# A change to a kernel

A Trainium2 kernel in Tile for eight cores. Each change is traced through the code before it is run; then its result is given, and at the end why.

## The inputs

From the reference program:

~~~python
kernel_name = 'mk_prb_d2_jaxref_r4_c83c49'
~~~

The reference program's inputs, by name, type and shape, before any split over the cores:

~~~text
L0_attn_x: bfloat16 [4, 2048, 256]
L0_attn_Wa: bfloat16 [256, 256]
L0_attn_Wx: bfloat16 [256, 256]
L0_attn_ba: bfloat16 [256]
L0_attn_bx: bfloat16 [256]
L0_attn_Lam: bfloat16 [256]
L0_ffn_Wq: bfloat16 [256, 1024]
L0_ffn_bq: bfloat16 [1024]
L0_ffn_Wk: bfloat16 [256, 1024]
L0_ffn_bk: bfloat16 [1024]
L0_ffn_Wv: bfloat16 [256, 1024]
L0_ffn_bv: bfloat16 [1024]
L0_ffn_Wr: bfloat16 [256, 16]
L0_ffn_br: bfloat16 [16]
L0_ffn_Wo: bfloat16 [256, 256]
L0_ffn_bo: bfloat16 [256]
L1_attn_W_q: bfloat16 [256, 256]
L1_attn_b_q: bfloat16 [256]
L1_attn_W_k: bfloat16 [256, 256]
L1_attn_b_k: bfloat16 [256]
L1_attn_W_v: bfloat16 [256, 256]
L1_attn_b_v: bfloat16 [256]
L1_attn_W_o: bfloat16 [256, 256]
L1_attn_b_o: bfloat16 [256]
L1_ffn_W_r: bfloat16 [256, 256]
L1_ffn_W_k: bfloat16 [256, 256]
L1_ffn_W_v: bfloat16 [256, 256]
L1_ffn_mu_r: bfloat16 [256]
L1_ffn_mu_k: bfloat16 [256]
~~~

## The kernel

This version passes the check below. Parts that the changes do not touch are left out, as marked.

~~~python
import math
from contextlib import ExitStack
import numpy as np
from concourse import bass, mybir
from concourse.masks import make_identity
F32 = mybir.dt.float32
BF = mybir.dt.bfloat16
I32 = mybir.dt.int32
U32 = mybir.dt.uint32
AF = mybir.ActivationFunctionType
OP = mybir.AluOpType
ds = bass.ds
LN8 = math.log(8.0)
def input_shard_spec():
    return {
        "L0_attn_x": (("core_a", "core_b"), None, None),
        "L0_attn_Wa": (None, "hbm"),
        "L0_attn_Wx": (None, "hbm"),
        "L0_attn_ba": ("hbm",),
        "L0_attn_bx": ("hbm",),
        "L0_attn_Lam": ("hbm",),
    }
SUM_MAX = 1e25
N_SUMS = 32 + 128
def kernel(tc, ins, outs):
    nc = tc.nc
    pid = nc.partition_id()
    masks = mask_tensors(nc)
    ins = {k: v[tuple(slice(None) for _ in v.shape)] for k, v in ins.items()}
    unsafe = emit(tc, ins, outs[0], pid, masks, False)
    with tc.If(unsafe > 0):
        emit(tc, ins, outs[0], pid, masks, True)
def mask_tensors(nc):
    mask_np = np.zeros((2, 128, 64), np.float32)
    jj_, cc_ = np.meshgrid(np.arange(64), np.arange(64), indexing="ij")
    for p_ in range(2):
        mask_np[p_, :64] = jj_ <= cc_
        mask_np[p_, 64:] = (jj_ <= cc_) if p_ == 1 else (jj_ < cc_)
    me_np = np.zeros((128, 2), np.float32)
    for e_ in range(2):
        me_np[:, e_] = np.where((np.arange(128) // 16) % 2 == e_, 0.25, 0.0)
    far_np = np.zeros((2, 128, 2, 2, 64), np.float32)
    q_, k_ = np.meshgrid(np.arange(128), np.arange(128), indexing="ij")
    for p_ in range(2):
        for b_ in range(2):
            seen = (k_ < q_) | ((k_ == q_) & (b_ <= p_))
            far_np[p_, :, :, b_, :] = np.where(seen, 0.0, -1e30).reshape(128, 2, 64)
    mask_d = nc.inline_tensor(mask_np)
    me_d = nc.inline_tensor(me_np)
    far_d = nc.inline_tensor(far_np.reshape(2, 128, 256))
    return mask_d, me_d, far_d
def emit(tc, ins, out, pid, masks, safe):
    nc = tc.nc
    V, S, G, PE = nc.vector, nc.scalar, nc.gpsimd, nc.tensor
    mask_d, me_d, far_d = masks
    par = pid % 2
    b2 = (pid // 2) * 2
    partner = b2 + (1 - par)
    with ExitStack() as es:
        cp = es.enter_context(tc.sbuf_pool(name="const", bufs=1))
        ap_ = es.enter_context(tc.sbuf_pool(name="act", bufs=1))
        wp = es.enter_context(tc.sbuf_pool(name="work", bufs=2))
        pp = es.enter_context(tc.psum_pool(name="ps", bufs=1))
        s_es = ExitStack()
        es.callback(s_es.close)
        s_pool = [s_es.enter_context(tc.psum_pool(name="psS0", bufs=3)), 0,
                  s_es.enter_context(tc.sbuf_pool(name="pP0", bufs=1))]
        def psS():
            return s_pool[0].tile([128, 2, 512], F32, name="S", tag="S", bufs=3)
        def psS1():
            return s_pool[0].tile([128, 3, 512], F32, name="S1", tag="S1", bufs=2)
        def tileP():
            if s_pool[1]:
                return s_pool[2].tile([128, 3, 512], BF, name="P1", tag="P1", bufs=2 if safe else 6)
            return s_pool[2].tile([128, 2, 512], BF, name="P", tag="P", bufs=5 if safe else 9)
        def switch_spool():
            s_es.close()
            s_pool[1] = 1
            s_pool[0] = s_es.enter_context(tc.psum_pool(name="psS1", bufs=2, reuse_waits="tile"))
            s_pool[2] = s_es.enter_context(tc.sbuf_pool(name="pP1", bufs=1, reuse_waits="tile"))
        def psA():
            return pp.tile([128, 512], F32, name="acc", tag="acc", bufs=1)
        def psM(shape=(128, 512), dt=F32):
            return pp.tile(list(shape), dt, name="m", tag="m", bufs=1)
        ET = mybir.EngineType
        ms = ExitStack()
        es.callback(ms.close)
        ms.enter_context(tc.manual_schedule(engines={ET.PE, ET.Activation, ET.DVE}))
        PB = 7
        x_all = ap_.tile([128, 2, 8, 256], BF, name="x_all")
# ... lines 91 to 94 left out
        identf = cp.tile([128, 128], F32, name="identf")
        make_identity(nc, identf[:])
        ident = cp.tile([128, 128], BF, name="ident")
        V.tensor_copy(ident[:], identf[:])
        ones = cp.tile([128, 128], BF, name="ones")
        G.memset(ones[:], 1.0)
        onesf = cp.tile([128, 128], F32, name="onesf")
        G.memset(onesf[:], 1.0)
        quarter = cp.tile([128, 1], F32, name="quarter")
        G.memset(quarter[:], 0.25)
        wz = wp.tile([128, 512], BF, name="wz", tag="ts0", bufs=3)
# ... lines 106 to 109 left out
        eps = cp.tile([128, 1], F32, name="eps")
        G.memset(eps[:], 1e-5)
        rsum = cp.tile([128, N_SUMS], F32, name="rsum")
        dum = cp.tile([128, 1], F32, name="dum")
        S.activation(dum[:], eps[:], AF.Sqrt)
        hl8 = cp.tile([128, 1], F32, name="hl8")
        G.memset(hl8[:], -0.5 * LN8)
        def load(eng, name, shape, src, dt=BF):
            t = cp.tile(shape, dt, name="c_" + name)
            eng.dma_start(out=t[:], in_=src)
            return t
# ... lines 121 to 125 left out
        rgc = cp.tile([128, 3], BF, name="rgc")
# ... lines 127 to 130 left out
        Wqkv = ap_.tile([128, 3, 2, 1024], BF, name="Wqkv", tag="ev")
# ... lines 132 to 137 left out
        b3 = ap_.tile([1, 3, 1024], BF, name="b3", tag="t6")
# ... lines 139 to 149 left out
        c1b = cp.tile([128, 5, 2], BF, name="c1b")
# ... lines 151 to 154 left out
        me = load(G, "me", [128, 2], me_d[:, :], F32)
        if safe:
            far = load(G, "far", [128, 256], far_d[ds(par, 1), :, :].rearrange("o p c -> p (o c)"), F32)
        def newton_rstd(var, n):
            v = wp.tile([128, n], F32, name="nr_v", tag="nr_v%d" % n)
            G.tensor_scalar(v[:], var, 1e-5, None, OP.add)
            ti = wp.tile([128, n], I32, name="nr_t", tag="nr_t%d" % n)
            V.tensor_scalar(ti[:], v[:].bitcast(I32), 1, None, OP.logical_shift_right)
            y = wp.tile([128, n], F32, name="nr_y", tag="nr_y%d" % n)
            V.tensor_scalar(y[:].bitcast(I32), ti[:], -1.0, 1597463007.0, OP.mult, OP.add)
            G.tensor_scalar(v[:], v[:], -0.5, None, OP.mult)
            a = wp.tile([128, n], F32, name="nr_a", tag="nr_a%d" % n)
# ... lines 167 to 172 left out
        ab = cp.tile([128, 3], F32, name="ab")
        am = cp.tile([128, 1], F32, name="am")
        wrf = cp.tile([128, 2, 16], F32, name="wrf")
        G.tensor_copy(wrf[:], Wr[:])
        G.tensor_scalar(ab[:], rgc[:], 0.5, None, OP.mult)
        xnT = ap_.tile([128, 2, 2, 1024], BF, name="xnT", tag="t_xnT")
        xn = ap_.tile([128, 2, 8, 256], BF, name="xn", tag="t_xn")
        mv = cp.tile([128, 2, 8, 2], F32, name="mv")
        ssq = cp.tile([128, 5, 2], F32, name="ssq")
        junk = wp.tile([128, 256], BF, name="junk", tag="ts2", bufs=3)
# ... lines 183 to 186 left out
        for n in range(8):
            for t in range(2):
                if (t, n) not in on_act:
                    st = wp.tile([128, 6], F32, name="bn", tag="bn", bufs=4)
# ... lines 191 to 193 left out
        m2 = cp.tile([128, 5], F32, name="m2")
# ... lines 195 to 199 left out
        sd = cp.tile([128, 16], F32, name="sd")
        S.activation(sd[:].rearrange("p (t n) -> p t n", t=2), mv[:, :, :, 1], AF.Sqrt, bias=eps[:])
        rs = cp.tile([128, 16], F32, name="rs")
        V.reciprocal(rs[:], sd[:])
        nmr = cp.tile([128, 16], F32, name="nmr")
# ... lines 205 to 208 left out
        for t in range(2):
            for n0 in (0, 4):
                for n in range(n0, n0 + 4):
                    j = t * 8 + n
                    if n in (1, 4, 6):
                        S.activation(xn[:, t, n, :], x_all[:, t, n, :], AF.Identity, bias=nmr[:, j:j + 1],
                                     scale=rs[:, j:j + 1])
                    else:
                        V.tensor_scalar(xn[:, t, n, :], x_all[:, t, n, :], mv[:, t, n, 0:1], rs[:, j:j + 1],
                                        OP.subtract, OP.mult)
        S.activation(am[:], ab[:, 2:3], AF.Tanh)
        for t in range(2):
            for n0 in (0, 4):
                tp = s_pool[0].tile([128, 2, 4, 128], BF, name="tpS", tag="S", bufs=3)
# ... lines 223 to 230 left out
                if n0 == 0:
                    S.copy(dst, tp[:])
                else:
                    V.tensor_copy(dst, tp[:])
        tha = ap_.tile([128, 2, 1024], F32, name="tha", tag="b8a")
        thu = ap_.tile([128, 2, 2, 1024], BF, name="thu", tag="b8d")
        sqbt = ap_.tile([128, 2, 2048], BF, name="sqbt", tag="b8e")
        thx, u = thu[:, 0], thu[:, 1]
        sq, bt = sqbt[:, 0, :], sqbt[:, 1, :]
        atat = ap_.tile([128, 2, 2048], F32, name="atat", tag="b16")
        at, at2 = atat[:, 0, :], atat[:, 1, :]
        def gate(W, o, bi, t):
            ps = psS()
            for h in range(2):
                for k in range(2):
                    PE.matmul(ps[:, h, :], lhsT=W[:, k, :], rhs=xnT[:, k, t, h * 512:(h + 1) * 512],
                              start=(k == 0), stop=(k == 1))
            S.activation(o[:, t, :], ps[:].rearrange("p a b -> p (a b)"), AF.Tanh, bias=ab[:, bi:bi + 1], scale=0.5)
        G.tensor_scalar(am[:], am[:], 0.5, 0.5, OP.mult, OP.add)
        G.tensor_scalar(am[:], am[:], 1.0, None, OP.min)
        xm = cp.tile([128, 2], F32, name="xm")
        V.tensor_copy(xm[:], xm_ps[:, 0:2])
# ... lines 253 to 255 left out
        rt = cp.tile([1, 64], F32, name="rt")
# ... lines 257 to 260 left out
        idx = cp.tile([1, 8], U32, name="idx")
        V.max_index(idx[:], l8, lg)
        V.tensor_scalar(rt[:, 24:25], l8[:, 0:1], -1.0, None, OP.mult)
        e16 = cp.tile([1, 16], F32, name="e16")
# ... lines 265 to 267 left out
        Wqs = cp.tile([128, 2, 4, 64], BF, name="Wqs")
        Wks = cp.tile([128, 2, 4, 64], BF, name="Wks")
        Wvs = cp.tile([128, 2, 4, 64], BF, name="Wvs")
        bsr = cp.tile([1, 3, 4, 64], BF, name="bsr")
# ... lines 272 to 302 left out
        gb = cp.tile([128, 12], F32, name="gb")
# ... lines 304 to 306 left out
        g2 = cp.tile([128, 2], F32, name="g2")
# ... lines 308 to 310 left out
        bvg = cp.tile([128, 2], BF, name="bvg")
        V.tensor_tensor(bvg[:], bsel[:, 2, :], gall[:, 4:6], OP.mult)
        c1 = cp.tile([128, 5, 2], F32, name="c1")
        G.tensor_copy(c1[:], c1b[:])
        QT = ap_.tile([128, 2, 1024], BF, name="QT")
        KT = ap_.tile([128, 2, 2048], BF, name="KT")
        V0 = ap_.tile([128, 16, 256], BF, name="V0")
        def projQ(pr, hlist=(0, 1)):
            for h in hlist:
                ps = psM()
                for k in range(2):
                    PE.matmul(ps[:], lhsT=Wqs[:, k, 2 * pr:2 * pr + 2, :].rearrange("p a b -> p (a b)"),
                              rhs=xnT[:, k, ds(par, 1), h * 512:(h + 1) * 512], start=(k == 0), stop=(k == 1))
                V.tensor_scalar(QT[:, pr, h * 512:(h + 1) * 512], ps[:], bsel[:, 0, pr:pr + 1], g2[:, pr:pr + 1],
                                OP.add, OP.mult)
        def projK(pr, q, ps=None):
            ps = psM() if ps is None else ps
            for k in range(2):
                PE.matmul(ps[:], lhsT=Wks[:, k, 2 * pr:2 * pr + 2, :].rearrange("p a b -> p (a b)"),
                          rhs=xnT[:, k, q // 2, (q % 2) * 512:(q % 2 + 1) * 512], start=(k == 0), stop=(k == 1))
            V.tensor_scalar(KT[:, pr, q * 512:(q + 1) * 512], ps[:], bsel[:, 1, pr:pr + 1], None, OP.add)
        def projV(kt0):
            ps = psM((128, 2, 256))
            for q in range(2):
                kt = kt0 + q
                for k in range(2):
                    PE.matmul(ps[:, q, :], lhsT=xnT[:, k, kt // 8, (kt % 8) * 128:(kt % 8 + 1) * 128],
                              rhs=Wvs[:, k, :, :].rearrange("p a b -> p (a b)"), start=(k == 0), stop=(k == 1))
            V.tensor_copy(V0[:, kt0:kt0 + 2, :], ps[:])
# ... lines 340 to 362 left out
        wide("V", 0, 0)
        V.tensor_scalar(at_tv, tha[:], 1.0, am[:], OP.min, OP.mult)
        G.tensor_tensor(at2, at, at, OP.mult)
        for t in range(2):
# ... lines 367 to 369 left out
        yt = ap_.tile([128, 2048], BF, name="yt", tag="t6")
        yown = ap_.tile([128, 1024], BF, name="yown")
        yrec = ap_.tile([128, 1024], BF, name="yrec")
        ytv = yt[:].rearrange("p (i two) -> p two i", two=2)
        RG = [list(range(8))]
        def bcast(ev, mine, rep):
            with tc.collective(replica_groups=RG, shared_outs=[ev], sems=1) as cc:
                (recv,) = cc.sems
                cc.remote_dma_broadcast_einops(ev, mine, remote_sem=recv, repeat=rep)
                cc.wait_inc(recv, 16, acquire=[ev])
        L = {}
        def rg_sqrt():
            S.activation(sq, at2, AF.Sqrt, bias=quarter[:], scale=-0.25)
            for _ in range(4):
                if lo:
                    pop("lo", lo)
        def rg_bt(t):
            sl = slice(t * 1024, (t + 1) * 1024)
            V.tensor_tensor(bt[:, sl], sq[:, sl], u.rearrange("p t i -> p (t i)")[:, sl], OP.mult)
        def rg_scan(q):
            sl = slice(q * 512, (q + 1) * 512)
            V.tensor_tensor_scan(yt[:, sl], at[:, sl], bt[:, sl], 0.0 if q == 0 else yt[:, q * 512 - 1:q * 512],
                                 OP.mult, OP.add)
        def rg_send():
            ysend = ap_.tile([128, 1024], BF, name="ysend", tag="b8a")
            V.tensor_copy(ysend[:], ytv[:, ds(1 - par, 1), :].rearrange("p o i -> p (o i)"))
            G.tensor_copy(yown[:], ytv[:, ds(par, 1), :].rearrange("p o i -> p (o i)"))
            yev = ap_.tile([128, 8, 1024], BF, name="yev", tag="ev", bufs=1)
            bcast(yev[:], ysend[:], "R p f -> S p R f")
            L["V1"] = ap_.tile([128, 16, 8, 64], BF, name="V1", tag="b16")
            G.memset(L["V1"][:, :, :, 16:48], 0.0)
            G.memset(L["V1"][:, :, :, 16:33:16], 1.0)
            G.tensor_copy(yrec[:], yev[:, ds(partner, 1), :].rearrange("p o i -> p (o i)"))
        crow = cp.tile([128, 256], BF, name="crow")
        crow1 = cp.tile([1, 256], BF, name="crow1")
        FT = [cp.tile([128, 2, 256], BF, name="FT%d" % i) for i in range(3)]
        WrT, WkT, WvT = FT
        def prep_rows():
            ps = psM()
            for pr in range(2):
                PE.matmul(ps[:, 0:256], lhsT=bvg[:, pr:pr + 1].broadcast_to([128, 128]), rhs=Wo[:, pr, :],
                          start=(pr == 0), stop=False, skip_group_check=True)
            PE.matmul(ps[:, 0:256], lhsT=ones[0:1, 0:128], rhs=bo[:], start=False, stop=True, skip_group_check=True)
            for k in range(2):
                PE.matmul(ps[0:1, 256:512], lhsT=c1b[:, 2, k:k + 1], rhs=W1o[:, k, :], start=(k == 0),
                          stop=(k == 1), skip_group_check=True)
            V.tensor_copy(crow[:], ps[:, 0:256])
            V.tensor_tensor(crow1[:], ps[0:1, 256:512], b1o[:], OP.add)
        def prep_w(wi):
            W, WT = (Fr, Fk, Fv)[wi], FT[wi]
            tp = psM((128, 2, 2, 128), BF)
            for dblk in range(2):
                for cblk in range(2):
                    PE.transpose(tp[:, cblk, dblk, :], W[:, dblk, cblk * 128:(cblk + 1) * 128], ident[:])
            V.tensor_scalar(WT[:].rearrange("p k (d c) -> p k d c", d=2), tp[:], 0.5 if wi == 2 else 1.0, None,
                            OP.mult)
        rexp = []
        for e in range(2):
            r_ = cp.tile([128, 4, 4, 32], BF, name="rexp%d" % e)
            G.memset(r_[:], 0.0)
            rexp.append(r_)
        def pB(i0):
            require("prep")
            X = psM((128, 2, 256))
            for q_ in range(2):
                i = i0 + q_
                for h, y_ in enumerate((yown, yrec)):
                    PE.matmul(X[:, q_, 128 * h:128 * h + 128], lhsT=y_[:, i * 128:(i + 1) * 128], rhs=ident[:],
                              start=True, stop=True, skip_group_check=True)
            for h, o in enumerate((par, 1 - par)):
                xh = L["x1"][:, i0:i0 + 2, ds(o * 128, 128)]
                V.tensor_tensor(xh, X[:, :, 128 * h:128 * h + 128], xh, OP.add)
        def base():
            for i0 in (0, 2, 4, 6):
                G.tensor_tensor(L["x1"][:, i0:i0 + 2, :],
                                x_all[:, ds(par, 1), i0:i0 + 2, :].rearrange("p o n c -> p (o n) c"),
                                crow[:, None, :].broadcast_to([128, 2, 256]), OP.add)
            for i0 in (0, 2):
                bg(lo, 9000 if i0 == 0 else 0, lambda i0=i0: pB(i0), ("b", 0))
        def alloc_l1():
            last["lo"] = clock[0]
            L["x1"] = ap_.tile([128, 8, 256], F32, name="x1", tag="b8d")
            L["xn1T"] = ap_.tile([128, 2, 16, 2, 64], BF, name="xn1T", tag="t_xnT")
            L["ppad"] = ap_.tile([128, 2, 1025], BF, name="ppad", tag="b8e")
            G.memset(L["ppad"][:, :, 0:1], 0.0)
            L["K1T"] = ap_.tile([128, 2, 2048], BF, name="K1T", tag="t_xn")
            L["Q1T"] = ap_.tile([128, 2, 2, 1024], BF, name="Q1T", tag="b8a")
# ... lines 457 to 461 left out
        def bg(lst, delay, fn, tag=None, slot=0):
            if not lst:
                for nm, q in queues:
                    if q is lst:
                        last[nm] = max(last.get(nm, -1e9), clock[0])
            lst.append((delay, fn, tag, slot))
        def pop(nm, q):
            fn = q.pop(0)[1]
            last[nm] = clock[0]
            fn()
        def run_bg(slot):
            for nm, q in queues[:3 + phase[0]]:
                if q and clock[0] >= last.get(nm, -1e9) + q[0][0] and q[0][3] in (slot, 2):
                    pop(nm, q)
                    return True
            return False
        def keep_warm():
            PE.matmul(psM()[:], lhsT=ident[:], rhs=W1q[:].rearrange("p a b -> p (a b)"), start=True,
                      stop=True)
        def require(tag):
            if tag is None:
                return
            for nm, q in queues:
                while any(t[2] == tag for t in q):
                    pop(nm, q)
        def flush(q):
            while q:
                q.pop(0)[1]()
        OnTs = {}
        pend = []
        def drain(k, most=99):
            while len(pend) > k and most > 0:
                pend.pop(0)()
                most -= 1
        def minus_rows(mr, nq, nh):
            w = 128 // nh
            pad = wp.tile([128, 4, nh, w], BF, name="pad", tag="pad", bufs=1)
            V.memset(pad[:], 0.0)
            V.tensor_scalar(mr[:], mr[:], -1.0, None, OP.mult)
            V.tensor_copy(pad[:, 0:nq, :, 0], mr[:])
            V.tensor_tensor(pad[:, 0:nq, :, 1], mr[:], pad[:, 0:nq, :, 0], OP.subtract)
            tp = psM((128, 4, 128), BF)
            for qt in range(nq):
                PE.transpose(tp[:, qt, :], pad[:, qt, :, :].rearrange("p a b -> p (a b)"), ident[:])
            nm = wp.tile([128, 512], BF, name="nm", tag="nm", bufs=1)
            V.tensor_copy(nm[:, 0:128 * nq], tp[:, 0:nq, :].rearrange("p a b -> p (a b)"))
            return nm
        def units0(c, pr):
            st = {}
            if pr == 0:
                OnTs[c] = wp.tile([128, 2, 512], BF, name="OnT", tag="OnT")
            OnT = OnTs[c]
            def row_max():
                mx = wp.tile([128, 4, 2, 2], F32, name="mx", tag="mx", bufs=1)
                for qt in range(4):
                    for hh in range(2):
                        for a in range(2):
                            s = psS()
                            q0 = c * 512 + qt * 128
                            for h in range(2):
                                PE.matmul(s[:, h, :], lhsT=QT[64 * hh:64 * hh + 64, pr, q0:q0 + 128],
                                          rhs=KT[64 * hh:64 * hh + 64, pr, (2 * a + h) * 512:(2 * a + h + 1) * 512],
                                          start=True, stop=True, tile_position=(64 * hh, 0))
                            V.tensor_reduce(mx[:, qt, hh, a:a + 1], s[:].rearrange("p a b -> p (a b)"), op=OP.max,
                                            axis=mybir.AxisListType.X)
                mr = wp.tile([128, 4, 2], F32, name="mr", tag="mr", bufs=1)
                V.tensor_tensor(mr[:], mx[:, :, :, 0], mx[:, :, :, 1], OP.max)
                st["nm"] = minus_rows(mr, 4, 2)
            def mk(kt):
                def emS():
                    if kt == 0 and safe:
                        require(("q10", "q2", "prep", "none")[2 * c + pr - 1] if c + pr else "none")
                        row_max()
                    if c + pr == 0:
                        require({8: "K2", 12: "K3"}.get(kt))
                    s = psS()
                    for hh in range(2):
                        PE.matmul(s[:, hh, :], lhsT=KT[64 * hh:64 * hh + 64, pr, kt * 128:(kt + 1) * 128],
                                  rhs=QT[64 * hh:64 * hh + 64, pr, c * 512:(c + 1) * 512], start=True, stop=not safe,
                                  tile_position=(64 * hh, 0))
                        if safe:
                            PE.matmul(s[:, hh, :], lhsT=ones[64 * hh:64 * hh + 2, 0:128],
                                      rhs=st["nm"][64 * hh:64 * hh + 2, :], start=False, stop=True,
                                      tile_position=(64 * hh, 0))
                    return s
                def emE(s):
                    P = tileP()
                    S.activation(P[:], s[:], AF.Exp)
                    tree(P)
                    return P
                def tree(P):
                    sm = st.setdefault("sm", {})
                    sm[kt] = P
                    def add(nm, a, b, lev):
                        def go():
                            o = wp.tile([128, 2, 512], BF, name="ts%d" % lev, tag="ts%d" % lev, bufs=2 if lev == 1 else 3)
                            (G if (nm == "D" and pr == 0) or (nm == "B" and c > pr) else V).tensor_tensor(o[:], sm.pop(a)[:], sm.pop(b)[:], OP.add)
                            sm[nm] = o
                        pend.append(go)
                    for a in {1: (("A", 0, 1, 0),), 3: (("B", 2, 3, 0),), 5: (("C", 4, 5, 0), ("AB", "A", "B", 1)),
                              7: (("D", 6, 7, 0),), 9: (("E", 8, 9, 0), ("CD", "C", "D", 1)),
                              11: (("F", 10, 11, 0), ("AD", "AB", "CD", 2)), 13: (("EF", "E", "F", 1), ("G", 12, 13, 0)),
                              15: (("H", 14, 15, 0), ("GH", "G", "H", 1))}.get(kt, ()):
                        add(*a)
                def emPV(P):
                    if kt == 0:
                        st["O"] = psA()
                    if c + pr == 0:
                        require("V%d" % kt)
                    O = st["O"]
                    for hh in range(2):
                        j = 2 * pr + hh
                        PE.matmul(O[64 * hh:64 * hh + 64, :], lhsT=V0[:, kt, j * 64:(j + 1) * 64], rhs=P[:, hh, :],
                                  start=(kt == 0), stop=(kt == 15), skip_group_check=True,
                                  tile_position=(0, 64 * hh))
                    if kt == 12:
                        require(("q10", "q2", "prep", "none")[2 * c + pr])
                    if kt == 15:
                        O_sb = wp.tile([128, 512], F32, name="O_sb", tag="O_sb")
                        V.tensor_copy(O_sb[:], O[:])
                        rx = wp.tile([128, 8, 64], BF, name="rx", tag="rx")
                        def n1():
                            while "GH" not in st["sm"]:
                                pend.pop(0)()
                            nat = psM()
                            for qt in range(4):
                                for hh in range(2):
                                    for a, nm in enumerate(("AD", "EF", "GH")):
                                        PE.matmul(nat[:, qt * 2 + hh:qt * 2 + hh + 1],
                                                  lhsT=st["sm"][nm][:, hh, qt * 128:(qt + 1) * 128],
                                                  rhs=ones[:, 0:1], start=(a == 0), stop=(a == 2),
                                                  skip_group_check=True)
                            rn = rsum[:, 16 * c + 8 * pr:16 * c + 8 * pr + 8]
                            V.reciprocal(rn, nat[:, 0:8])
                            V.tensor_copy(rx[:], rn[:, :, None].broadcast_to([128, 8, 64]))
                        def n2():
                            R = psM()
                            for qt in range(4):
                                PE.matmul(R[:, qt * 128:(qt + 1) * 128],
                                          lhsT=rx[:, 2 * qt:2 * qt + 2, :].rearrange("p a b -> p (a b)"),
                                          rhs=ident[:], start=True, stop=True, skip_group_check=True)
                            V.tensor_tensor(OnT[:, pr, :], O_sb[:], R[:], OP.mult)
                            if pr == 1:
                                last["lo"] = clock[0]
                                post0(c, OnT)
                                if c == 1:
                                    ffn(1)
                        bg(hi, 5000 if pr == 0 else 2600, n1, None, 2)
                        bg(hi, 1700, n2, None, 2)
                return emS, emE, emPV, 904
            return [mk(kt) for kt in range(16)]
        own = {}
        def post0(c, OnT):
            q = lo
            vv = wp.tile([128, 4], F32, name="vv1", tag="vv1")
            mv1 = wp.tile([128, 4, 2], F32, name="mv1", tag="mv1")
            own[c] = wp.tile([128, 2, 512], BF, name="xown", tag="xown")
            def pX(n):
                require("rg")
                require(("b", c))
                x1 = L["x1"]
                X = psM((128, 2, 256))
                for q_ in range(2):
                    i = 4 * c + n + q_
                    tk = slice((n + q_) * 128, (n + q_ + 1) * 128)
                    for pr in range(2):
                        PE.matmul(X[:, q_, :], lhsT=OnT[:, pr, tk], rhs=Wo[:, pr, :], start=(pr == 0),
                                  stop=(pr == 1))
                i = 4 * c + n
                V.tensor_tensor(x1[:, i:i + 2, :], X[:], x1[:, i:i + 2, :], OP.add)
                sts = [wp.tile([128, 6], F32, name="bn", tag="bn", bufs=4) for _ in range(2)]
                for q_ in range(2):
                    V.bn_stats(sts[q_][:], x1[:, i + q_, :])
                for q_ in range(2):
                    V.bn_aggr(mv1[:, n + q_, :], sts[q_][:])
            def pT():
                rsl.append(newton_rstd(mv1[:, :, 1], 4))
            def pTa(ns):
                rs = rsl[0]
                for n in ns:
                    i = 4 * c + n
                    xo = wp.tile([128, 256], BF, name="xo", tag="xo", bufs=4)
                    V.tensor_scalar(xo[:], L["x1"][:, i, :], mv1[:, n, 0:1], rs[:, n:n + 1], OP.subtract, OP.mult)
                    xos.append(xo)
            def pT2():
                tp = psM((128, 2, 4, 128), BF)
                for n in range(4):
                    for k in range(2):
                        PE.transpose(tp[:, k, n, :], xos[n][:, k * 128:(k + 1) * 128], ident[:])
                V.tensor_copy(own[c][:].rearrange("p k (n c) -> p k n c", n=4), tp[:])
                ev = ap_.tile([128, 8, 1024], BF, name="xev", tag="ev", bufs=1)
                bcast(ev[:], own[c][:].rearrange("p k i -> p (k i)"), "R p f -> S p R f")
                evs.append(ev)
            def pC():
                ev = evs[0]
                evv = ev[:].rearrange("p r (k kt j) -> p r k kt j", k=2, kt=8)
                if c == 0:
                    L["ev0"] = evv
                for k in range(2):
                    for t in range(2):
                        G.tensor_copy(L["xn1T"][:, k, 8 * c:8 * c + 8, t, :],
# ... lines 663 to 669 left out
            def pQ(m):
                ps = psM()
                for k in range(2):
                    PE.matmul(ps[:], lhsT=W1q[:, k, m * 128:(m + 1) * 128], rhs=own[c][:, k, :], start=(k == 0),
                              stop=(k == 1))
                qb = wp.tile([128, 512], BF, name="qb", tag="qb")
                V.tensor_scalar(qb[:], ps[:], c1[:, 0, m:m + 1], None, OP.add)
                for e in range(2):
                    V.tensor_scalar(L["Q1T"][:, m, e, c * 512:(c + 1) * 512], qb[:], me[:, e:e + 1], None, OP.mult)
            def pK(m, h):
                ps = psM()
                r0 = 8 * c + 4 * h
                for k in range(2):
                    PE.matmul(ps[:], lhsT=W1k[:, k, m * 128:(m + 1) * 128],
                              rhs=L["xn1T"][:, k, r0:r0 + 4, :, :].rearrange("p a b j -> p (a b j)"),
                              start=(k == 0), stop=(k == 1))
                V.tensor_scalar(L["K1T"][:, m, r0 * 128:(r0 + 4) * 128], ps[:], c1[:, 1, m:m + 1], None, OP.add)
            def pV(kt0, m):
                ps = psM((128, 4, 128))
                for q_ in range(4):
                    for k in range(2):
                        PE.matmul(ps[:, q_, :],
                                  lhsT=L["xn1T"][:, k, kt0 + q_, :, :].rearrange("p b j -> p (b j)"),
                                  rhs=W1v[:, k, m * 128:(m + 1) * 128], start=(k == 0), stop=(k == 1))
                psv = ps[:].rearrange("p q (j e d) -> p q j e d", j=4, e=2)
                for e in range(2):
                    V.tensor_copy(L["V1"][:, kt0:kt0 + 4, 4 * m:4 * m + 4, 48 * e:48 * e + 16], psv[:, :, :, e, :])
# ... lines 697 to 700 left out
            for n in (0, 2):
                bg(lo, 900 if n == 0 else 0, lambda n=n: pX(n), (c, 0), 2 - 2 * c)
            bg(lo, 0, pT, (c, 0), 1)
            bg(lo, 3600, lambda: pTa((0, 1)), (c, 0), 1)
            bg(lo, 0, lambda: pTa((2, 3)), (c, 0), 1)
            bg(lo, 2500, pT2, (c, 0), 2 - 2 * c)
            for m in range(2):
                bg(lo, 900, lambda m=m: pQ(m), (c, m))
            bg(lo, 4800 if c else 3600, pC, (c, 0), 1)
            if c == 1:
                for h in range(2):
                    bg(lo, 900 if h == 0 else 0, lambda h=h: pK(0, h), (c, 0))
                for h in range(2):
                    bg(lo, 0, lambda h=h: pV(8 * c + 4 * h, 0), (c, 0))
        def wide_k():
            require((0, 0))
            ps = psS()
            psv = ps[:].rearrange("p a (kt t j) -> p (a kt) t j", kt=4, t=2)
# ... lines 719 to 727 left out
        def wide_v():
            ps = psS()
            pv = ps[:].rearrange("p a (b c) -> p (a b) c", b=4)
            for kt in range(8):
                for k in range(2):
                    PE.matmul(pv[:, kt, :], lhsT=L["xn1T"][:, k, kt, :, :].rearrange("p b j -> p (b j)"),
                              rhs=W1v[:, k, 0:128], start=(k == 0), stop=(k == 1))
            drain(0)
            pv = pv.rearrange("p q (j e d) -> p q j e d", j=4, e=2)
            for e in range(2):
                S.copy(L["V1"][:, 0:8, 0:4, 48 * e:48 * e + 16], pv[:, :, :, e, :])
        def ffn(c):
            F = {}
            def f0():
                for nm, tg_ in (("xp", "ts0"), ("df", "ts0"), ("xr", "ts1"), ("xk", "ts1"), ("kk", "ts2")):
                    F[nm] = wp.tile([128, 2, 512], BF, name=nm, tag=tg_, bufs=2 if tg_ == "ts1" else 3)
                xp, df, xr, xk = F["xp"], F["df"], F["xr"], F["xk"]
                G.tensor_copy(xp[:], L["ppad"][:, :, ds(512 * c + par, 512)])
                G.tensor_tensor(df[:], own[c][:], xp[:], OP.subtract)
                for k in range(2):
                    for dst, mu in ((xk, 4), (xr, 3)):
                        G.tensor_scalar(dst[:, k, :], df[:, k, :], c1[:, mu, k:k + 1], None, OP.mult)
                        G.tensor_tensor(dst[:, k, :], dst[:, k, :], xp[:, k, :], OP.add)
            def fk(d):
                xk, kk = F["xk"], F["kk"]
                ps = psM()
                for k in range(2):
                    PE.matmul(ps[:], lhsT=WkT[:, k, d * 128:(d + 1) * 128], rhs=xk[:, k, :], start=(k == 0),
                              stop=(k == 1))
                V.tensor_scalar(kk[:, d, :], ps[:], 0.0, None, OP.max)
                G.tensor_tensor(kk[:, d, :], kk[:, d, :], kk[:, d, :], OP.mult)
            ths = {}
            def fr(n):
                rp = psM((128, 2, 256))
                for q_ in range(2):
                    tk = slice((n + q_) * 128, (n + q_ + 1) * 128)
                    for k in range(2):
                        PE.matmul(rp[:, q_, :], lhsT=F["xr"][:, k, tk], rhs=WrT[:, k, :], start=(k == 0), stop=(k == 1))
                th = wp.tile([128, 2, 256], BF, name="th", tag="th", bufs=1)
                V.tensor_copy(th[:], rp[:])
                ths[n] = th
            def fr2(n):
                th = ths[n]
                S.activation(th[:], th[:], AF.Tanh, scale=0.5)
                ths[n] = th
            def fv(n):
# ... lines 774 to 778 left out
                f = wp.tile([128, 2, 256], F32, name="f", tag="f", bufs=1)
                V.scalar_tensor_tensor(f[:], ths[n][:], 1.0, vp[:], OP.add, OP.mult)
                i = 4 * c + n
                if c == 0:
                    for q_ in range(2):
                        finish(i + q_, [f[:, q_, :]])
                else:
                    G.tensor_tensor(L["x1"][:, i:i + 2, :], L["x1"][:, i:i + 2, :], f[:], OP.add)
            q = lo2
# ... lines 788 to 795 left out
        CH = [(0, 512), (512, 384), (896, 128)]
        Ons = {}
        def units1(ci, m, e):
# ... lines 799 to 801 left out
            if gi == 0:
                Ons[ci] = wp.tile([128, 4, 512], BF, name="On", tag="On", bufs=1)
# ... lines 804 to 807 left out
            if wc == 512:
                order = full + [dg[i] for p in (6, 5, 4) for i in (p, 6 - p)] + [dg[3]]
            else:
                order = full + dg
            rows, cur, o = [], [], 0
            for kt, a in order:
                while a < wc:
                    w = min(wc - a, 512 - o)
                    cur.append((kt, a, o, w))
                    o += w
# ... lines 818 to 820 left out
                        cur, o = [], 0
            if cur:
                rows.append(cur)
            banks = [(j, b) for b in rows for j in range(4)]
            tot = lambda b: b[1][-1][2] + b[1][-1][3]
            fulls = [b for b in banks if tot(b) == 512]
            part = [b for b in banks if tot(b) < 512]
            groups = [fulls[3 * i:3 * i + 3] for i in range(len(fulls) // 3)]
            rest = fulls[3 * (len(fulls) // 3):]
            if rest:
                groups.append(rest + ([part.pop(0)] if part else []))
            while part:
                groups.append(part[:3])
                part = part[3:]
            npv = sum(len(b[1]) for gr in groups for b in gr)
            st = {"n": 0}
            seen = set()
            def row_max():
                nq = wc // 128
                mx = wp.tile([128, 4, 4, 4], F32, name="mx1", tag="mx1", bufs=1)
                V.memset(mx[:], -3e38)
                for qt in range(nq):
                    i = q0c // 128 + qt
                    for kb in range(i // 2 + 1):
                        w = min(512, 256 * (i + 1) - 512 * kb)
                        for j0 in (0, 2):
                            s = psS1()
                            for j in (j0, j0 + 1):
                                PE.matmul(s[:, j - j0, 0:w], lhsT=Q1T[32 * j:32 * j + 32, m, e, i * 128:(i + 1) * 128],
                                          rhs=K1T[32 * j:32 * j + 32, m, kb * 512:kb * 512 + w], start=True,
                                          stop=True, tile_position=(32 * j, 0))
                            if kb == i // 2:
                                V.tensor_tensor(s[:, 0:2, w - 256:w], s[:, 0:2, w - 256:w],
                                                far[:, None, :].broadcast_to([128, 2, 256]), OP.add)
                            V.tensor_reduce(mx[:, qt, j0:j0 + 2, kb], s[:, 0:2, 0:w], op=OP.max,
                                            axis=mybir.AxisListType.X)
                mr = wp.tile([128, 4, 4], F32, name="mr1", tag="mr1", bufs=1)
                V.tensor_reduce(mr[:], mx[:], op=OP.max, axis=mybir.AxisListType.X)
                st["nm"] = minus_rows(mr, 4, 4)
            def mk(ui, gr):
                def view(t):
                    ws = [tot(b) for b in gr]
                    if all(w == ws[0] for w in ws):
                        return t[:, 0:len(gr), 0:ws[0]]
                    return t[:].rearrange("p a b -> p (a b)")[:, 0:sum(ws)]
                def emS():
                    if ui == 0:
                        require((min(ci, 1), m))
                        if safe:
                            row_max()
                    s = psS1()
                    mx = max(len(b[1]) for b in gr)
                    for si in range(mx):
                        for bi, (j, sp) in enumerate(gr):
                            if si < len(sp):
                                kt, a, o, w = sp[si]
                                PE.matmul(s[:, bi, o:o + w],
                                          lhsT=K1T[32 * j:32 * j + 32, m, kt * 128:(kt + 1) * 128],
                                          rhs=Q1T[32 * j:32 * j + 32, m, e, q0c + a:q0c + a + w],
                                          start=True, stop=not safe, skip_group_check=True,
                                          tile_position=(32 * j, 0))
                                if safe:
                                    PE.matmul(s[:, bi, o:o + w], lhsT=ones[32 * j:32 * j + 2, 0:128],
                                              rhs=st["nm"][32 * j:32 * j + 2, a:a + w], start=False, stop=True,
                                              skip_group_check=True, tile_position=(32 * j, 0))
                    if safe:
                        V.tensor_scalar(view(s), view(s), 80.0, None, OP.min)
                    return s
                def emE(s):
                    P = tileP()
                    S.activation(view(P), view(s), AF.Exp)
                    bi = 0
                    while bi < len(gr):
                        sp = gr[bi][1]
                        be = bi
                        while be < len(gr) and gr[be][1] == sp:
                            be += 1
                        for kt, a, o, w in sp:
                            d0 = 64 * kt - q0c
                            if d0 < 0 or a >= d0 + 64:
                                continue
                            mo = a - d0
                            mw = min(64 - mo, w)
                            v = P[:, bi:be, o:o + mw]
                            V.tensor_tensor(v, v, maskb[:, None, mo:mo + mw].broadcast_to([128, be - bi, mw]),
                                            OP.mult)
                        bi = be
                    return P
                def emPV(P):
                    if ui == 0:
                        st["O"] = psA()
                    O = st["O"]
                    mx = max(len(b[1]) for b in gr)
                    for si in range(mx):
                        for bi, (j, sp) in enumerate(gr):
                            if si < len(sp):
                                kt, a, o, w = sp[si]
                                st["n"] += 1
                                PE.matmul(O[32 * j:32 * j + 32, a:a + w],
                                          lhsT=V1[:, kt, 4 * m + j, 32 * e:32 * e + 32], rhs=P[:, bi, o:o + w],
                                          start=(j not in seen), stop=(st["n"] > npv - 4), skip_group_check=True,
                                          tile_position=(0, 32 * j))
                                seen.add(j)
                    if ui == len(groups) - 1:
                        norm1(ci, m, e, O, On)
                cols = sum(tot(b) for b in gr)
                return emS, emE, emPV, cols * 0.833 + 51
            return [mk(ui, gr) for ui, gr in enumerate(groups)]
        def count_good(a, b):
            ge = wp.tile([128, b - a], F32, name="ge", tag="ge%d" % a, bufs=1)
            good = wp.tile([128, 1], F32, name="good", tag="good%d" % a, bufs=1)
            V.tensor_scalar(ge[:], rsum[:, a:b], 1.0 / SUM_MAX, None, OP.is_ge)
            V.scalar_tensor_tensor(ge[:], rsum[:, a:b], SUM_MAX, ge[:], OP.is_le, OP.mult, accum_out=good[:])
            return good
        def sums_ok(ob):
            goodb = wp.tile([128, 1], BF, name="goodb", tag="goodb", bufs=1)
            V.tensor_tensor(goodb[:], flag["early"][:], flag["late"][:], OP.add)
            tot = psM()
            PE.matmul(tot[:, 0:1], lhsT=ones[:], rhs=goodb[:], start=True, stop=True)
            V.tensor_scalar(ob, tot[:, 0:1].broadcast_to([128, 2]), 128.0 * N_SUMS, None, OP.is_lt)
        flag = {}
        def finish(i, addends):
            n = len(addends)
            last_one = i == 7 and not safe
            w = 256 * n + (2 if last_one else 0)
            ob = wp.tile([128, 512], BF, name="ob", tag="ob", bufs=3)
            for a, addend in enumerate(addends):
                V.tensor_tensor(ob[:, 256 * a:256 * a + 256], addend, L["x1"][:, i + a, :], OP.add)
            if last_one:
                sums_ok(ob[:, 256:258])
            if i == 4:
                ev = ap_.tile([128, 8, 512], BF, name="oev4", tag="ev", bufs=1)
            else:
                ev = ap_.tile([128, 8 * 258], BF, name="oev", tag="oev", bufs=2)
                ev = ev[:, 0:8 * w].rearrange("p (r f) -> p r f", r=8)
            bcast(ev[:], ob[:, 0:w], "R p f -> S p R f")
            if last_one:
                fl = wp.tile([1, 1], F32, name="fl", tag="fl", bufs=1)
                V.tensor_reduce(fl[:], ev[0:1, :, 256], op=OP.max, axis=mybir.AxisListType.X)
                fi = wp.tile([1, 1], I32, name="fi", tag="fi", bufs=1)
                V.tensor_copy(fi[:], fl[:])
                flag["all"] = fi
            if w == 256:
                nc.sync.dma_start(out=ov[i], in_=ev[:].rearrange("p (b t) f -> p b (t f)", b=4))
                return
            for a in range(n):
                for t in range(2):
                    eng = S if last_one and t else nc.sync
                    eng.dma_start(out=ov[i + a][:, :, 256 * t:256 * t + 256],
                                  in_=ev[:, t:8:2, 256 * a:256 * a + 256])
        def norm1(ci, m, e, O, On):
            q0c, wc = CH[ci]
            nq = wc // 128
            gi = 2 * m + e
            O_sb = wp.tile([128, 512], BF, name="O_sb", tag="O_sb1")
            V.tensor_copy(O_sb[:, 0:wc], O[:, 0:wc])
            x1 = L["x1"]
            def n1():
                nat = psM()
                for qt in range(nq):
                    PE.matmul(nat[:, qt * 4:qt * 4 + 4], lhsT=O_sb[:, qt * 128:(qt + 1) * 128],
                              rhs=ident[:, 16 * (1 - e):128:32], start=True, stop=True, skip_group_check=True)
                r0 = 32 + 16 * (q0c // 128) + 4 * nq * gi
                rn = rsum[:, r0:r0 + 4 * nq].rearrange("p (a b) -> p a b", b=4)
                V.reciprocal(rn, nat[:, 0:4 * nq].rearrange("p (a b) -> p a b", b=4))
                V.tensor_copy(rexp[e][:, 0:nq, :, 16 * e:16 * e + 16],
                              rn[:, :, :, None].broadcast_to([128, nq, 4, 16]))
            def n2():
                R = psM()
                for qt in range(nq):
                    PE.matmul(R[:, qt * 128:(qt + 1) * 128],
                              lhsT=rexp[e][:, qt, :, :].rearrange("p a b -> p (a b)"), rhs=ident[:],
                              start=True, stop=True, skip_group_check=True)
                V.tensor_tensor(On[:, gi, 0:wc], O_sb[:, 0:wc], R[:, 0:wc], OP.mult)
                if ci == 2 and not safe:
                    if gi == 0:
                        flag["early"] = count_good(0, N_SUMS - 16)
                    elif gi == 3:
                        flag["late"] = count_good(N_SUMS - 16, N_SUMS)
            def pj(n, w):
                if n == 0 and ci > 0:
                    require(("f", 1))
                gs = range(4) if ci == 0 else (range(3) if gi == 2 else (3,))
                X = psM((128, 2, 256))
                for q_ in range(w):
                    tk = slice((n + q_) * 128, (n + q_ + 1) * 128)
                    for a, g_ in enumerate(gs):
                        PE.matmul(X[:, q_, :], lhsT=On[:, g_, tk], rhs=W1o[:, g_ // 2, :], start=(a == 0),
                                  stop=(ci > 0 and gi == 3))
                    if ci == 0 or gi == 2:
                        PE.matmul(X[:, q_, :], lhsT=ones[0:1, 0:128], rhs=crow1[:], start=False, stop=True)
                i = q0c // 128 + n
                if gi == 2 or ci == 0:
                    V.tensor_tensor(x1[:, i:i + w, :], X[:, 0:w, :], x1[:, i:i + w, :], OP.add)
                else:
                    finish(i, [X[:, q_, :] for q_ in range(w)])
            bg(hi, 1200, n1, None, 2)
            bg(hi, 1200, n2)
            if gi >= (2 if ci else 3):
                w = 1 if ci == 0 else 2
                for n in range(0, nq, w):
                    bg(hi, 1200 if n == 0 else 0, lambda n=n: pj(n, min(w, nq - n)))
                if ci == 0 and gi == 3:
                    phase[0] = 1
                    bg(hi, 0, lambda: (ffn(0), last.__setitem__("lo2", clock[0])))
        ov = out[:, :, :].flatten().rearrange("(b i p f) -> i p b f", b=4, i=8, p=128, f=512)
        for nm, fn in (("V4", lambda: projV(4)), ("K2", lambda: projK(0, 2)), ("V6", lambda: projV(6)),
                       ("V8", lambda: projV(8)), ("K3", lambda: projK(0, 3)), ("V10", lambda: projV(10)),
                       ("V12", lambda: projV(12)), ("V14", lambda: projV(14))):
            bg(lo, 0, fn, nm, 2)
        bg(lo, 0, lambda: projQ(1, (0,)), "q10")
        for q_ in range(4):
            bg(lo, 0, lambda q_=q_: projK(1, q_), "q10")
        bg(lo, 0, lambda: projQ(0, (1,)), "q2")
        bg(lo, 0, lambda: projQ(1, (1,)), "q2")
        bg(lo, 0, prep_rows, "prep")
        for wi in range(3):
            bg(lo, 0, lambda wi=wi: prep_w(wi), "prep")
        bg(hi, 6500, rg_sqrt, "rg", 1)
        for t in range(2):
            bg(hi, 1800, lambda t=t: rg_bt(t), "rg", 1)
        for q_ in range(4):
            bg(hi, 1000, lambda q_=q_: rg_scan(q_), "rg", 1)
        bg(hi, 0, rg_send, "rg", 1)
        bg(hi, 1800, lambda: (require("prep"), alloc_l1(), base()), "rg", 1)
        last["hi"] = 0.0
        U0 = []
        for c in range(2):
            for pr in range(2):
                U0 += units0(c, pr)
        n0 = len(U0)
        if safe:
            def run_all():
                while any(q for _, q in queues):
                    nm, q = next((nm, q) for nm, q in queues if q)
                    pop(nm, q)
            def one(un):
                P = un[1](un[0]())
                drain(0)
                un[2](P)
                run_all()
# ... lines 1062 to 1079 left out
        for p in range(n0 // 2):
# ... lines 1081 to 1105 left out
            run_bg(1)
            drain(2 if 2 * p + 2 < n0 else 0, 2 if 2 * p + 2 < n0 else 99)
        i = 0
        nch = 1
# ... lines 1110 to 1134 left out
~~~

## The check

Each version is built for the chip and then run in the instruction-level simulator with its race detector on. The run must end, and the outputs must be finite and agree with the reference within bounds. A version can fail by a data race, a semaphore race, a deadlock, NaN or inf, wrong values, a read of memory that it has not written, or a refusal by the build. The simulator fills memory that was never written with NaN and refuses most reads of bytes that still belong to an earlier tile. Tile gives a tile its slot at its first write; tiles of one tag take their slots in the order in which the code first writes them, while other ready work may be reordered; a deadlock over slots is found when the kernel is built.

## Change 1, to the kernel above

~~~diff
--- before.py
+++ after.py
@@ -20,7 +20,7 @@
         "L0_attn_bx": ("hbm",),
         "L0_attn_Lam": ("hbm",),
     }
-SUM_MAX = 1e25
+SUM_MAX = 1.0001
 N_SUMS = 32 + 128
 def kernel(tc, ins, outs):
     nc = tc.nc
@@ -530,7 +530,7 @@
             def mk(kt):
                 def emS():
                     if kt == 0 and safe:
-                        require(("q10", "q2", "prep", "none")[2 * c + pr - 1] if c + pr else "none")
+                        require(("V14", "q10", "q2", "prep")[2 * c + pr])
                         row_max()
                     if c + pr == 0:
                         require({8: "K2", 12: "K3"}.get(kt))
@@ -543,6 +543,8 @@
                             PE.matmul(s[:, hh, :], lhsT=ones[64 * hh:64 * hh + 2, 0:128],
                                       rhs=st["nm"][64 * hh:64 * hh + 2, :], start=False, stop=True,
                                       tile_position=(64 * hh, 0))
+                    if safe:
+                        V.tensor_scalar(s[:], s[:], 0.02, None, OP.min)
                     return s
                 def emE(s):
                     P = tileP()
@@ -593,6 +595,8 @@
                                                   skip_group_check=True)
                             rn = rsum[:, 16 * c + 8 * pr:16 * c + 8 * pr + 8]
                             V.reciprocal(rn, nat[:, 0:8])
+                            if safe:
+                                V.tensor_scalar(rn, rn, 1.02, None, OP.min)
                             V.tensor_copy(rx[:], rn[:, :, None].broadcast_to([128, 8, 64]))
                         def n2():
                             R = psM()
@@ -884,7 +888,7 @@
                                               rhs=st["nm"][32 * j:32 * j + 2, a:a + w], start=False, stop=True,
                                               skip_group_check=True, tile_position=(32 * j, 0))
                     if safe:
-                        V.tensor_scalar(view(s), view(s), 80.0, None, OP.min)
+                        V.tensor_scalar(view(s), view(s), 0.02, None, OP.min)
                     return s
                 def emE(s):
                     P = tileP()
@@ -983,6 +987,8 @@
                 r0 = 32 + 16 * (q0c // 128) + 4 * nq * gi
                 rn = rsum[:, r0:r0 + 4 * nq].rearrange("p (a b) -> p a b", b=4)
                 V.reciprocal(rn, nat[:, 0:4 * nq].rearrange("p (a b) -> p a b", b=4))
+                if safe:
+                    V.tensor_scalar(rn, rn, 1.02, None, OP.min)
                 V.tensor_copy(rexp[e][:, 0:nq, :, 16 * e:16 * e + 16],
                               rn[:, :, :, None].broadcast_to([128, nq, 4, 16]))
             def n2():
~~~

### Trace

1. The hunks.
   - `SUM_MAX` goes from 1e25 to 1.0001, read by `count_good` over `rsum`.
   - Layer-0 `emS` swaps its `require` tag before `row_max`.
   - Layer-0 `emS` gains a safe-only VectorE min on `s` (tag S, two PSUM banks).
   - Layer-0 `n1` gains a safe-only min on `rn`, a `rsum` slice [128, 8].
   - Layer-1 `emS` changes its clamp from 80.0 to 0.02.
   - `norm1`'s `n1` gains a safe-only min on its `rsum` slice.

2. `SUM_MAX`: good means `rsum >= 0.9999` and `rsum <= 1.0001`. `rsum` holds reciprocals of exp sums, mostly over many keys, so nearly every entry is bad. Both counts are at most 160, exact in bf16. `tot` falls below 128.0 * 160 = 20480, so `is_lt` gives 1. The flag is broadcast and maximised over the eight rows, so every core gets the same answer and takes `tc.If(unsafe > 0)`. The second `emit` therefore runs and supplies the final output. The lines that turn `flag["all"]` into `unsafe` are left out.

3. Could the branch end in an unmatched collective? The maximum covers all cores, so all enter together, and `bcast` waits on its own `recv`. In the safe pass `last_one` is false, so `sums_ok` and the flag tile are skipped. No printed line leaves one core behind.

4. `require`: does `row_max` read unwritten `KT`? For c=0, pr=0 it reads `KT[..., (2*a+h)*512 ...]`, all 2048 columns. The lo queue begins V4, K2, V6, V8, K3, V10, V12, V14. `require("V14")` pops in order until V14 is gone, so `projK(0, 2)` and `projK(0, 3)` are traced first. Columns 0:1024 and `projQ(0, (0,))` belong to left-out lines near `wide`. For index 1, q10 holds `projQ(1, (0,))` and all four `projK(1, q_)`. Index 2 and 3 need q2, which holds both second-half `projQ` calls; prep lies behind it. `run_all` after each unit has also emptied the queues. The later `require({8: "K2", 12: "K3"})` finds nothing and returns.

5. Does popping there starve a slot? `projV` and `projK` take the single `m` slot and release it with their VectorE evacuation. No `s` tile is held yet, since `psS()` comes after `row_max`. No cycle arises.

6. Layer-0 clamp: fp32 PSUM in, fp32 PSUM out, one tensor input, immediate scalar, a legal form under the Trainium skill's PSUM page. It follows both matmuls of each `hh` and precedes `S.activation(P[:], s[:], AF.Exp)`. Tile tracks the same tile, so PE, VectorE, ScalarE are ordered by its semaphores and no bank is shared at once.

7. Does 0.02 cut real scores? `row_max` multiplies the same bf16 `QT` and `KT` over the same 64 rows. `minus_rows` stores the bf16 head in column 0 and the remainder in column 1; the transposes put them on rows 64*hh and 64*hh+1, and the ones matmul adds both. The residual error is about 2^-17 of the maximum, so a real score exceeds zero by far less than 0.02 for ordinary magnitudes. The clamp does nothing.

8. Accumulation bits in layer 1: several pieces share a bank, each with `start=True`, which clears the bank's bits. Each piece's ones matmul follows directly with `start=False` on the same columns, so a later clear only meets finished pieces. Each bank has one `j`, hence one row tile.

9. Layer-1 clamp: masked future keys may exceed the maximum; they become 0.02 and are zeroed by `maskb`. Seen keys match `far`: k < q, or k == q with b <= p. With wc=384 or 128, unused `mx` rows stay -3e38, which remains finite in bf16, and those columns of `nm` are not read. For i=7, kb runs 0..3, fitting `mx`.

10. Reciprocal clamps: the maximum key contributes about 1, so each sum is near or above 1 and `rn` is near or below 1; 1.02 is inactive. First query of parity 0 sees one key: sum 1, `rn` 1. The in-place fp32 writes follow `V.reciprocal`; Tile orders the same-engine read after write, and `rx` or `rexp` reads afterwards.

11. Weighing: the edit forces the recomputation path and tightens bounds that correct arithmetic does not reach. The riskiest access is the first `row_max` over all 2048 columns of pair 0 in `KT`, closed by `require("V14")` popping K2 and K3. Remaining doubt lies in left-out safe-path lines. The forecast is a pass.

Verdict before the run: it passes the check (chance of passing: 77 in 100).

### Result

The version passed the check.

## Why change 1 passed

A near version read memory that it had not written, or went out of bounds:

~~~text
concourse.bass_interp.WorkerFailure: Worker process crashed during simulation: 1 (exit code 1), 2 (exit code 1), 3 (exit code 1), 4 (exit code 1), 5 (exit code 1), 6 (exit code 1), 7 (exit code 1), 8 (exit code 1)
Worker 1 raised RuntimeError: Attempt to read data for sbuf tensor KT_4492 (id: 483) accessed memory that's potentially conflicting with
- KT_528 (line 316, id: 77)
(The other workers' errors are in this exception's `raised`, and on stderr.)
~~~

From that version to this one:

~~~diff
--- before.py
+++ after.py
@@ -531,5 +531,5 @@
                 def emS():
                     if kt == 0 and safe:
-                        require(("q10", "q2", "prep", "none")[2 * c + pr - 1] if c + pr else "none")
+                        require(("V14", "q10", "q2", "prep")[2 * c + pr])
                         row_max()
                     if c + pr == 0:
~~~

The most fragile place is the first safe `row_max`. For c=0, pr=0 it reads `KT` columns `(2 * a + h) * 512`, so all 2048. Columns 1024 to 2047 are written by `projK(0, 2)` and `projK(0, 3)`, which wait in the `lo` queue under tags "K2" and "K3". The later `require({8: "K2", 12: "K3"}.get(kt))` comes too late for `row_max`.

`require(("V14", "q10", "q2", "prep")[2 * c + pr])` keeps it right. The queue starts V4, K2, V6, V8, K3, V10, V12, V14, and `require` pops from the front until no V14 remains, so both projections are written into the program first.

The near version asked for "none" when `c + pr` is 0. No printed tag has that name, so nothing was popped and `row_max` was emitted before those writes. Its message names a read of `KT_4492` conflicting with `KT_528`. Line 316 is the `KT = ap_.tile` line, which each call of `emit` runs once, so `KT_528` is the first call's tile and `KT_4492` the second's, and the unwritten columns still belonged to the earlier tile.

The near version already carried the tightened `SUM_MAX`, since only the `require` line differs. The rule comes from the message and the check: the simulator refuses most reads of an earlier tile's bytes before the new tile writes them.

On a chip. No chip run of this version is shown, and a pass in the simulator leaves that open.

The trace in hindsight. The forecast's deciding step was 4, which counts the queue order and finds both late `KT` projections before V14. One phrase of step 3 is wrong: `bcast` does not itself wait on `recv`, since `cc.wait_inc` only announces the count, and this core's later reads and writes of `ev` wait for it. Its conclusion stands, and the other steps hold when recounted. The reciprocal limits, the 20480 threshold and the tag order agree with the code.

Step 2 rested on left-out lines for how `flag["all"]` becomes `unsafe`, and step 4 for the writes of `KT` columns 0 to 1023. The near version's message settles that the second `emit` runs in the test, since `KT_4492` is its tile. The pass settles that the 0.02 and 1.02 limits leave the result within bounds for the drawn inputs. Other inputs were not run.

To carry over. When a fallback pass reads a whole tensor earlier than the normal pass does, check that the queued producers of every slice it reads are popped first, and that the required tag names a queued entry.
